# A change to a kernel

A Trainium2 kernel in Tile for eight cores. Each change is traced through the code before it is run; then its result is given, and at the end why.

## The inputs

From the reference program:

~~~python
kernel_name = 'mk_macaron_d1_jaxref_r8_0dc3fc'
~~~

The reference program's inputs, by name, type and shape, before any split over the cores:

~~~text
L0_attn_hidden_states: bfloat16 [16, 256, 128]
L0_attn_Wq: bfloat16 [128, 128]
L0_attn_Wk: bfloat16 [128, 128]
L0_attn_Wv: bfloat16 [128, 128]
L0_attn_Wo: bfloat16 [128, 128]
L0_ffn_gate_w: bfloat16 [8, 128]
L0_ffn_expert_bias: bfloat16 [8]
L0_ffn_w1: bfloat16 [8, 128, 352]
L0_ffn_w2: bfloat16 [8, 352, 128]
L0_ffn_w3: bfloat16 [8, 128, 352]
~~~

## The kernel

This version passes the check below.

~~~python
import numpy as np
import concourse.tile as tile
import concourse.bass as bass
from concourse import mybir
from concourse.masks import make_identity
from concourse.libnrt import PhysicalAddress, logical_to_physical_core_id
from concourse.kernels.custom_comms.operand import get_peer_info
BF = mybir.dt.bfloat16
F32 = mybir.dt.float32
I32 = mybir.dt.int32
ACTF = mybir.ActivationFunctionType
ALU = mybir.AluOpType
AX = mybir.AxisListType
ET = mybir.EngineType
NE, D, HID = 8, 128, 352
KC = (128, 128, 96)
EPS = 1e-5
LNEXP = "natural_log_exp_and_others"
def input_shard_spec():
    return {"L0_attn_hidden_states": (("core_a", "core_b", "hbm"), None, None)}
def constants():
    t = np.zeros((128, 38), np.float32)
    for p in range(128):
        t[p, (p % 32) // 8] = 1.0
        t[p, 4:12] = np.arange(8) - 100
        t[p, 12:20] = 8.0 ** np.arange(8)
        t[p, 20] = p if p < 8 else 0
        for e in range(8):
            t[p, 21 + e] = 1.0 if p < e else (-100.0 if p == e else 0.0)
        t[p, 29] = 1.0
        if p < 8:
            t[p, 30 + p] = p
    return t
def drive(main, side, every=1):
    for _ in main:
        for _ in range(every):
            next(side, None)
    for _ in side:
        pass
def kernel(tc, ins, outs):
    nc = tc.nc
    x_d = ins["L0_attn_hidden_states"]
    out = outs[0]
    V, S, G, T = nc.vector, nc.scalar, nc.gpsimd, nc.tensor
    tab_d = nc.inline_tensor(constants(), name="ctab")
    with tc.sbuf_pool(name="const", bufs=1) as cp, tc.sbuf_pool(name="work", bufs=1) as wp, \
            tc.psum_pool(name="ps", bufs=1, reuse_waits="tile") as pp_, \
            tc.manual_schedule(engines={ET.PE, ET.DVE, ET.Activation}):
        nbufs = {"S": 4, "a": 1, "m": 1, "o": 1, "y": 1}
        turn = [0]
        def bank(shape, dt, tags):
            turn[0] += 1
            tag = tags[turn[0] % len(tags)]
            return pp_.tile(shape, dt, name="ps_" + tag, tag=tag, bufs=nbufs[tag])
        S.preload_act_table_set(LNEXP)
        xb = cp.tile([128, 4, D], BF, name="xb")
        nc.sync.dma_start(out=xb[:].rearrange("p (b c) d -> p b c d", b=2),
                          in_=x_d.rearrange("b (p c) d -> p b c d", c=2))
        gate = cp.tile([8, D], BF, name="gate")
        nc.scalar.dma_start(out=gate[:], in_=ins["L0_ffn_gate_w"][:, :])
        tab = cp.tile([128, 38], F32, name="tab")
        nc.scalar.dma_start(out=tab[:], in_=tab_d[:, :])
        bias = cp.tile([128, NE], BF, name="bias")
        nc.scalar.dma_start(out=bias[:], in_=ins["L0_ffn_expert_bias"].rearrange("(o e) -> o e", o=1).to_broadcast([128, NE]))
        w1 = cp.tile([128, NE, HID], BF, name="w1")
        w3 = cp.tile([128, NE, HID], BF, name="w3")
        w2 = cp.tile([128, NE, 3, D], BF, name="w2")
        for lo, hi_ in ((0, 4), (4, 8)):
            for t, nm in ((w1, "L0_ffn_w1"), (w3, "L0_ffn_w3")):
                nc.sync.dma_start(out=t[:, lo:hi_, :], in_=ins[nm][lo:hi_, :, :].rearrange("e d h -> d e h"))
            nc.sync.dma_start(out=w2[:, lo:hi_, 0:2, :],
                              in_=ins["L0_ffn_w2"][lo:hi_, 0:256, :].rearrange("e (p k) d -> p e k d", k=2))
            nc.sync.dma_start(out=w2[0:96, lo:hi_, 2, :],
                              in_=ins["L0_ffn_w2"][lo:hi_, 256:352, :].rearrange("e p d -> p e d"))
        wqkvo = cp.tile([128, 4, D], BF, name="wqkvo")
        for i, nm in enumerate(("Wq", "Wk", "Wv", "Wo")):
            nc.sync.dma_start(out=wqkvo[:, i, :], in_=ins["L0_attn_" + nm][:, :])
        ident = cp.tile([128, 128], BF, name="ident")
        make_identity(nc, ident[:])
        epst = cp.tile([128, 1], F32, name="epst")
        G.memset(epst[:], EPS)
        cb = cp.tile([128, 38], BF, name="cb")
        G.tensor_copy(cb[:], tab[:])
        hmask = tab[:, 0:4]
        iota = tab[:, 4:12]
        pow8 = tab[:, 12:20]
        ecol = cb[:, 20:21]
        tri = cb[:, 21:29]
        ones = cb[:, 29:30]
        ediag = cb[:, 30:38]
        zero = cp.tile([128, 512], BF, name="zero")
        G.memset(zero[:], 0.0)
        Pm = cp.tile([128, 8], BF, name="Pm")
        us = cp.tile([128, 1], BF, name="us")
        w8 = cp.tile([128, 1], BF, name="w8")
        sT = cp.tile([128, 512], BF, name="sT")
        for t in (Pm, us, w8, sT):
            G.memset(t[:], 0.0)
        vaug = [cp.tile([128, 2, 16, 9], BF, name="vaug%d" % b) for b in range(2)]
        for b in range(2):
            G.memset(vaug[b][:, :, :, 8:9], 1.0)
        gT = cp.tile([128, 2, NE], BF, name="gT")
        gW = cp.tile([128, 2, NE], BF, name="gW")
        x1T = [wp.tile([128, 512], BF, name="x1T%d" % b) for b in range(2)]
        wT = cp.tile([128, 4, D], BF, name="wT")
        hiT = wp.tile([128, 512], BF, name="hiT")
        hb = [wp.tile([128, 512], BF, name="hb%d" % k) for k in range(3)]
        xs = [wp.tile([128, 512], BF, name="xs%d" % i) for i in range(2)]
        ez = wp.tile([128, 4, NE], F32, name="ez")
        mk = wp.tile([128, 4, NE], BF, name="mk")
        wgt = wp.tile([128, 4, NE], BF, name="wgt")
        x1 = [wp.tile([128, 2, D], F32, name="x1_%d" % b) for b in range(2)]
        x2 = [wp.tile([128, 2, D], F32, name="x2_%d" % b) for b in range(2)]
        kT = [wp.tile([128, 256], BF, name="kT%d" % b) for b in range(2)]
        qm = [wp.tile([128, 4, 256], BF, name="qm%d" % b) for b in range(2)]
        mine = [wp.tile([128, 2, D], BF, name="mine%d" % b) for b in range(2)]
        every = [wp.tile([128, 8, 256], BF, name="every%d" % b) for b in range(2)]
        for b in range(2):
            G.memset(every[b][:], 0.0)
        ofin = [None, None]
        idle_bank = [None]
        def warm(n):
            for _ in range(n if idle_bank[0] is not None else 0):
                T.matmul(idle_bank[0][:], lhsT=ident[:], rhs=zero[:], start=True, stop=True, skip_group_check=True)
        def copy(eng):
            return S.copy if eng is S else eng.tensor_copy
        def rsqrt_act(var, n, tag):
            r = wp.tile([128, n], F32, name="rstd", tag=tag + "rs")
            S.activation(r[:], var, ACTF.Ln, bias=epst[:])
            S.activation(r[:], r[:], ACTF.Exp, scale=-0.5)
            return r
        def ln_stats(x, n, tag):
            st = wp.tile([128, n, 6], F32, name="st", tag=tag + "st")
            mv = wp.tile([128, n, 2], F32, name="mv", tag=tag + "mv")
            for c in range(n):
                V.bn_stats(st[:, c, :], x[:, c, :])
            for c in range(n):
                V.bn_aggr(mv[:, c, :], st[:, c, :])
            return mv
        def gate_prep(tags):
            gs = cp.tile([8, 1], F32, name="gs")
            V.tensor_reduce(gs[:], gate[:], axis=AX.X, op=ALU.add)
            V.tensor_scalar(gs[:], gs[:], 1.0 / D, None, op0=ALU.mult)
            gh = cp.tile([8, 2, D], BF, name="gh")
            V.tensor_scalar(gh[:, 0, :], gate[:], gs[:], None, op0=ALU.subtract)
            V.scalar_tensor_tensor(gh[:, 1, :], gate[:], gs[:], gh[:, 0, :], op0=ALU.subtract, op1=ALU.subtract)
            pg = bank([128, 2, NE], BF, tags)
            for i in range(2):
                T.transpose(pg[:, i, :], gh[:, i, :], ident[0:8, 0:8])
            V.tensor_copy(gT[:], pg[:])
        def bc(t, n):
            return t.unsqueeze(2).to_broadcast([128, n, NE])
        def transposes(srcs, dst, tags, ev):
            pt = bank([128, len(srcs) * 128], BF, tags)
            for i, s in enumerate(srcs):
                T.transpose(pt[:, i * 128:(i + 1) * 128], s, ident[:])
            warm(2)
            copy(ev)(dst, pt[:])
        def select(rstd, c0, n, key):
            cs = slice(c0, c0 + n)
            sm = wp.tile([128, n], F32, name="sm", tag=key + "sm")
            V.tensor_reduce(sm[:], ez[:, cs, :], axis=AX.X, op=ALU.add)
            sel = wp.tile([128, n, NE], F32, name="sel", tag=key + "sel")
            for c in range(n):
                V.scalar_tensor_tensor(sel[:, c, :], bias[:], sm[:, c:c + 1], ez[:, c0 + c, :], op0=ALU.mult, op1=ALU.add)
            top = wp.tile([128, n, 8], F32, name="top", tag=key + "top")
            for c in range(n):
                V.max(top[:, c, :], sel[:, c, :])
            V.tensor_tensor(mk[:, cs, :], sel[:], top[:, :, 1:2].to_broadcast([128, n, NE]), op=ALU.is_ge)
            rr = wp.tile([128, n], F32, name="rr", tag=key + "rr")
            V.reciprocal(rr[:], sm[:])
            V.tensor_tensor(rr[:], rr[:], rstd[:], op=ALU.mult)
            return rr
        def weigh(rr, c0, n):
            for c in range(n):
                V.scalar_tensor_tensor(wgt[:, c0 + c, :], ez[:, c0 + c, :], rr[:, c:c + 1], mk[:, c0 + c, :],
                                       op0=ALU.mult, op1=ALU.mult)
        def listing(rr, c0, n, key, tags, ev, res):
            pc = bank([8, 1], F32, tags)
            for c in range(4):
                T.matmul(pc[:], lhsT=mk[:, c, :], rhs=ones, start=c == 0, stop=c == 3)
            warm(1)
            V.tensor_scalar(us[0:8, :], pc[:], 0.5, None, op0=ALU.is_gt)
            weigh(rr, c0, n)
            px = bank([8, 1], F32, tags)
            T.matmul(px[:], lhsT=tri, rhs=us[:], start=True, stop=True)
            ps = bank([8, 512], BF, tags)
            for c in range(4):
                T.transpose(ps[:, c * 128:(c + 1) * 128], wgt[:, c, :], ident[:])
            warm(1)
            junk = wp.tile([8, 8], F32, name="junk", tag=key + "junk")
            with nc.allow_low_precision(reason="powers of eight"):
                V.scalar_tensor_tensor(junk[:], iota[0:8, :], px[:], pow8[0:8, :],
                                       op0=ALU.is_equal, op1=ALU.mult, accum_out=w8[0:8, :])
            V.tensor_scalar(Pm[0:8, :], iota[0:8, :], px[:], None, op0=ALU.is_equal)
            copy(ev)(sT[0:8, :], ps[:])
            pl = bank([1, 16], F32, tags)
            T.matmul(pl[:, 0:1], lhsT=w8[:], rhs=ecol, start=True, stop=True)
            warm(1)
            li = wp.tile([1, 1], I32, name="li", tag=key + "li")
            V.tensor_copy(li[:], pl[:, 0:1])
            res.append(li)
        def first_router(res, tags):
            xT = wp.tile([128, 512], BF, name="xT")
            transposes([xb[:, c, :] for c in range(4)], xT[:], tags, S)
            mv = ln_stats(xb, 4, "r1")
            gate_prep(tags)
            rstd = rsqrt_act(mv[:, :, 1], 4, "r1")
            lg = bank([128, 4, NE], F32, tags)
            for c in range(4):
                for j in range(2):
                    T.matmul(lg[:, c, :], lhsT=xT[:, c * 128:(c + 1) * 128], rhs=gT[:, j, :], start=j == 0, stop=j == 1)
            warm(4)
            m = wp.tile([128, 4], F32, name="m", tag="r1m")
            V.tensor_reduce(m[:], lg[:], axis=AX.X, op=ALU.max)
            z = wp.tile([128, 4, NE], F32, name="z", tag="r1z")
            V.tensor_tensor(z[:], lg[:], bc(m[:], 4), op=ALU.subtract)
            V.tensor_tensor(z[:], z[:], bc(rstd[:], 4), op=ALU.mult)
            hi = wp.tile([128, 4, D], BF, name="hi", tag="r1hi")
            for c in range(4):
                V.tensor_scalar(hi[:, c, :], xb[:, c, :], mv[:, c, 0:1], None, op0=ALU.subtract)
            S.activation(ez[:], z[:], ACTF.Exp)
            S.preload_act_table(ACTF.Silu)
            transposes([hi[:, c, :] for c in range(4)], hiT[:], tags, S)
            listing(select(rstd, 0, 4, "r1"), 0, 4, "r1", tags, S, res)
        def gate_parts(b, tags):
            xh = wp.tile([128, 2, D], BF, name="xh", tag="xh", bufs=2)
            xl = wp.tile([128, 2, D], BF, name="xl", tag="xl", bufs=2)
            G.tensor_copy(xh[:], x1[b][:])
            G.tensor_tensor(xl[:], x1[b][:], xh[:], op=ALU.subtract)
            yield
            transposes([xh[:, 0, :], xh[:, 1, :], xl[:, 0, :], xl[:, 1, :]], x1T[b][:], tags, V)
        def gate_through_wo(tags):
            pg = bank([128, NE], F32, tags)
            for j in range(2):
                T.matmul(pg[:], lhsT=wqkvo[:, 3, :], rhs=gT[:, j, :], start=j == 0, stop=j == 1)
            V.tensor_copy(gW[:, 0, :], pg[:])
            V.tensor_tensor(gW[:, 1, :], pg[:], gW[:, 0, :], op=ALU.subtract)
        def second(b, tags, ev, res, then_silu):
            key = "s%d" % b
            o = ofin[b]
            rl = wp.tile([128, 2, 16, 1], F32, name="rl", tag="rl", bufs=2)
            V.reciprocal(rl[:], o[:, :, :, 8:9])
            ao = wp.tile([128, 2, 16, 8], BF, name="ao", tag="ao", bufs=2)
            V.tensor_tensor(ao[:].rearrange("p a h d -> p (a h) d"), o[:].rearrange("p a h d -> p (a h) d")[:, :, 0:8],
                            rl[:].rearrange("p a h d -> p (a h) d").to_broadcast([128, 32, 8]), op=ALU.mult)
            yield
            aoT = wp.tile([128, 256], BF, name="aoT", tag="aoT", bufs=2)
            transposes([ao[:, sc, :, :].rearrange("p h d -> p (h d)") for sc in range(2)], aoT[:], tags, ev)
            yield
            py = bank([128, 2, D], F32, tags)
            for sc in range(2):
                T.matmul(py[:, sc, :], lhsT=aoT[:, sc * 128:(sc + 1) * 128], rhs=wT[:, 3, :], start=True, stop=True)
            lg = bank([128, 2, NE], F32, ["y"])
            for c in range(2):
                xh, xl, at = (t[:, o_ + c * 128:o_ + (c + 1) * 128] for t, o_ in ((x1T[b], 0), (x1T[b], 256), (aoT, 0)))
                terms = [(xh, gT, 0), (xh, gT, 1), (xl, gT, 0), (at, gW, 0), (at, gW, 1)]
                for i, (l, g, j) in enumerate(terms):
                    T.matmul(lg[:, c, :], lhsT=l, rhs=g[:, j, :], start=i == 0, stop=i == 4)
            warm(4)
            V.tensor_tensor(x2[b][:], py[:], x1[b][:], op=ALU.add)
            mv = ln_stats(x2[b], 2, key)
            yield
            rstd = rsqrt_act(mv[:, :, 1], 2, key)
            m = wp.tile([128, 2], F32, name="m", tag=key + "m")
            V.tensor_reduce(m[:], lg[:], axis=AX.X, op=ALU.max)
            z = wp.tile([128, 2, NE], F32, name="z", tag=key + "z")
            V.tensor_tensor(z[:], lg[:], bc(m[:], 2), op=ALU.subtract)
            hi = wp.tile([128, 2, D], BF, name="hi", tag=key + "hi")
            if then_silu:
                V.tensor_tensor(z[:], z[:], bc(rstd[:], 2), op=ALU.mult)
            for c in range(2):
                V.tensor_scalar(hi[:, c, :], x2[b][:, c, :], mv[:, c, 0:1], None, op0=ALU.subtract)
            if not then_silu:
                yield
                V.tensor_tensor(z[:], z[:], bc(rstd[:], 2), op=ALU.mult)
                yield
            S.activation(ez[:, 2 * b:2 * b + 2, :], z[:], ACTF.Exp)
            if then_silu:
                S.preload_act_table(ACTF.Silu)
            pt = bank([128, 256], BF, tags)
            for c in range(2):
                T.transpose(pt[:, c * 128:(c + 1) * 128], hi[:, c, :], ident[:])
            warm(4)
            yield
            rr = select(rstd, 2 * b, 2, key)
            if then_silu:
                copy(ev)(hiT[:, b * 256:(b + 1) * 256], pt[:])
                listing(rr, 2, 2, key, tags, S, res)
            else:
                yield
                copy(ev)(hiT[:, b * 256:(b + 1) * 256], pt[:])
                weigh(rr, 0, 2)
        why = "expert numbers and their count, made on chip from one-hot rows"
        def ffn(li, tags, yout):
            def scaled(i):
                sb = bank([128, 512], F32, tags)
                T.matmul(sb[:], lhsT=Pm[:, i:i + 1].to_broadcast([128, 128]), rhs=sT[:], start=True, stop=True)
                if i:
                    sc = wp.tile([128, 512], BF, name="sc", tag="sc", bufs=2)
                    S.copy(sc[:], sb[:])
                    return sc
                return sb
            def scale(i, sb):
                V.tensor_tensor(xs[i % 2][:], hiT[:], sb[:], op=ALU.mult)
            scale(0, scaled(0))
            W = nc.values_load(li[0:1, 0:1], engines=[ET.PE, ET.DVE, ET.Activation], min_val=0, max_val=8 ** 8 - 1,
                               skip_runtime_bounds_check_because=why)
            ids = [(W >> (3 * i)) & 7 for i in range(8)]
            y = bank([128, 4, D], F32, ["y"])
            yout.append(y)
            def mm2(e, k, first):
                M = KC[k]
                for c in range(4):
                    T.matmul(y[:, c, :], lhsT=hb[k][0:M, c * 128:(c + 1) * 128],
                             rhs=w2[0:M, bass.ds(e, 1), k, :].rearrange("p o d -> p (o d)"),
                             start=first and k == 0 and c == 0, stop=True, skip_group_check=True)
            def block(i):
                sb = None
                for k in range(3):
                    M = KC[k]
                    pair = tuple(bank([128, 512], F32, tags) for _ in range(2))
                    for dst, w in zip(pair, (w1, w3)):
                        wk = w[:, bass.ds(ids[i], 1), k:256:2] if k < 2 else w[:, bass.ds(ids[i], 1), 256:352]
                        T.matmul(dst[0:M, :], lhsT=wk.rearrange("p o d -> p (o d)"), rhs=xs[i % 2][:], start=True, stop=True)
                    sl = wp.tile([128, 512], BF, name="sl", tag="sl", bufs=3)
                    S.activation(sl[0:M, :], pair[0][0:M, :], ACTF.Silu)
                    if k == 0 and i < 7:
                        sb = scaled(i + 1)
                    if i > 0:
                        mm2(ids[i - 1], k, i == 1)
                    if k == 1 and i < 7:
                        scale(i + 1, sb)
                    V.tensor_tensor(hb[k][0:M, :], sl[0:M, :], pair[1][0:M, :], op=ALU.mult)
                    yield
            def deep(i):
                with tc.If(W > 8 ** i - 1, preferred_fallthrough_block=False) as c:
                    for _ in block(i):
                        pass
                    if i < 7:
                        deep(i + 1)
                    else:
                        for k in range(3):
                            mm2(ids[7], k, False)
                with c.Else():
                    for k in range(3):
                        mm2(ids[i - 1], k, False)
            yield
            yield from block(0)
            yield from block(1)
            yield from block(2)
            deep(3)
        def prep(b, y, tags, idle):
            V.scalar_tensor_tensor(x1[b][:], y[:, 2 * b:2 * b + 2, :], 0.5, xb[:, 2 * b:2 * b + 2, :], op0=ALU.mult, op1=ALU.add)
            mv = ln_stats(x1[b], 2, "at%d" % b)
            yield
            rstd = rsqrt_act(mv[:, :, 1], 2, "at%d" % b)
            yield
            xn = wp.tile([128, 2, D], BF, name="xn", tag="xn", bufs=2)
            for c in range(2):
                V.tensor_scalar(xn[:, c, :], x1[b][:, c, :], mv[:, c, 0:1], rstd[:, c:c + 1], op0=ALU.subtract, op1=ALU.mult)
            yield
            xnT = wp.tile([128, 256], BF, name="xnT", tag="xnT", bufs=2)
            transposes([xn[:, 0, :], xn[:, 1, :]], xnT[:], tags, S if idle else V)
            yield
            pq = bank([128, 256], F32, tags)
            pk = bank([128, 256], F32, tags)
            T.matmul(pq[:], lhsT=wT[:, 0, :], rhs=xnT[:], start=True, stop=True)
            T.matmul(pk[:], lhsT=wT[:, 1, :], rhs=xnT[:], start=True, stop=True)
            qT = wp.tile([128, 256], BF, name="qT", tag="qT", bufs=2)
            V.tensor_copy(qT[:], pq[:])
            copy(S if idle else V)(kT[b][:], pk[:])
            if not idle:
                yield
            for j in range(4):
                V.tensor_scalar(qm[b][:, j, :], qT[:], hmask[:, j:j + 1], None, op0=ALU.mult)
            yield
            pv = bank([128, 2, D], F32, tags)
            for c in range(2):
                T.matmul(pv[:, c, :], lhsT=xnT[:, c * 128:(c + 1) * 128], rhs=wT[:, 2, :], start=True, stop=True)
            V.tensor_copy(vaug[b][:, :, :, 0:8], pv[:].rearrange("p c (h d) -> p c h d", d=8))
        def attn():
            tiles = [(b, n, tci, gi) for b in range(2) for n in range(4) for tci in range(2) for gi in range(2)]
            sps, pts = {}, {}
            def score(t):
                b, n, tci, gi = tiles[t]
                g = n % 2 * 2 + gi
                r = slice(32 * g, 32 * g + 32)
                sps[t] = bank([128, 2, 256], F32, ["S"])
                T.matmul(sps[t][:], lhsT=kT[b][r, tci * 128: tci * 128 + 128],
                         rhs=qm[b][r, n // 2 * 2:n // 2 * 2 + 2, :], start=True, stop=True)
            def pv(b, n, q):
                gi, jj = q // 2, q % 2
                h = 4 * (n % 2 * 2 + gi) + 2 * (n // 2) + jj
                first = n == 0 and q == 0
                if first:
                    ofin[b] = bank([128, 2, 16, 9], F32, ["o"])
                o = ofin[b]
                for sc in range(2):
                    for tci in range(2):
                        T.matmul(o[:, sc, h, :], lhsT=pts[b, n, tci, gi][:, jj, sc * 128:(sc + 1) * 128],
                                 rhs=vaug[b][:, tci, h, :], start=first and sc == 0 and tci == 0,
                                 stop=tci == 1, skip_group_check=True)
            for t in range(4):
                score(t)
            yield
            for t in range(32):
                b, n, tci, gi = tiles[t]
                pe = wp.tile([128, 2, 256], BF, name="pe", tag="pe", bufs=12)
                S.activation(pe[:], sps[t][:], ACTF.Exp, scale=float(1 / np.sqrt(8)))
                pts[tiles[t]] = pe
                if t % 2:
                    for u in (t + 3, t + 4):
                        if u < 32:
                            score(u)
                    if t % 16 >= 4:
                        for u in (t - 5, t - 4):
                            pv(u // 16, u % 16 // 4, u % 4)
                if t == 15 or t == 31:
                    for u in range(t - 3, t + 1):
                        pv(b, 3, u % 4)
                yield
        def chain(*gens):
            for g in gens:
                yield from g
        def step(g, n=1):
            for _ in range(n):
                next(g, None)
        wide = ["S", "S", "S", "S", "a", "m", "o"]
        busy = ["m", "a"]
        r1 = []
        idle_bank[0] = bank([128, 512], F32, ["y"])
        warm(2)
        first_router(r1, ["m", "o", "S"])
        idle_bank[0] = None
        ys = []
        f0 = ffn(r1[0], wide, ys)
        step(f0, 7)
        pw = bank([128, 512], BF, ["o"])
        for i in range(4):
            T.transpose(pw[:, i * 128:(i + 1) * 128], wqkvo[:, i, :], ident[:])
        S.copy(wT[:], pw[:])
        gate_through_wo(["m"])
        step(f0, 99)
        S.preload_act_table_set(LNEXP)
        at = attn()
        p0 = prep(0, ys[0], ["m", "o", "a"], True)
        p1 = chain(prep(1, ys[0], busy, False), gate_parts(1, busy))
        g0 = gate_parts(0, busy)
        r2 = []
        step(p0, 3)
        step(p1)
        step(p0, 2)
        step(at)
        step(p0, 9)
        step(at, 3)
        step(p1)
        step(at, 2)
        step(g0)
        for _ in range(6):
            step(p1)
            step(at, 1)
        step(g0)
        step(p1, 9)
        step(at, 5)
        s0 = second(0, busy, V, r2, False)
        for n in (2, 1, 3, 1, 1, 1, 2, 1, 1, 1):
            step(s0)
            step(at, n)
        ys, ys2 = [], []
        step(at, 99)
        step(s0, 99)
        idle_bank[0] = bank([128, 512], F32, ["S"])
        warm(2)
        s1 = second(1, ["m", "o", "a"], V, r2, True)
        step(s1, 99)
        idle_bank[0] = None
        f1 = ffn(r2[0], wide, ys2)
        step(f1, 99)
        for b in range(2):
            V.scalar_tensor_tensor(mine[b][:], ys2[0][:, 2 * b:2 * b + 2, :], 0.5, x2[b][:], op0=ALU.mult, op1=ALU.add)
        ov = out.rearrange("(r b) (p c) d -> b r p c d", b=2, c=2)
        with tc.collective(replica_groups=[list(range(8))], shared_outs=[e[:] for e in every], sems=2) as cc:
            for arm in tc.SwitchCoreId([ET.Pool]):
                me = arm.logical % 8
                first = arm.logical - me
                chip = [PhysicalAddress.from_phys(logical_to_physical_core_id(first + r, arm.node_id_4),
                                                  node_id=arm.node_id_4) for r in range(8)]
                to = get_peer_info(chip[me], chip[0])
                for b in range(2):
                    cc.remote_dma(every[b][:, me, :], mine[b][:].rearrange("p c d -> p (c d)"), remote_sem=cc.sems[b],
                                  pid=chip[0].pnc, routing_id=chip[0].rid, dma_engine_mask=to.peer_dma_mask)
                if me == 0:
                    n = sum(bin(get_peer_info(c, chip[0]).peer_dma_mask).count("1") for c in chip)
                    for b in range(2):
                        cc.wait_inc(cc.sems[b], n, acquire=[every[b][:]])
        for b in range(2):
            ev_ = every[b][:].rearrange("p r (c d) -> p r c d", c=2)
            for h, eng in enumerate((nc.sync, S)):
                eng.dma_start(out=ov[b, 4 * h:4 * h + 4].rearrange("r p c d -> p r (c d)"),
                              in_=ev_[:, 4 * h:4 * h + 4].rearrange("p r c d -> p r (c d)"))
~~~

## The check

Each version is built for the chip and then run in the instruction-level simulator with its race detector on. The run must end, and the outputs must be finite and agree with the reference within bounds. A version can fail by a data race, a semaphore race, a deadlock, NaN or inf, wrong values, a read of memory that it has not written, or a refusal by the build. The simulator fills memory that was never written with NaN and refuses most reads of bytes that still belong to an earlier tile. Tile gives a tile its slot at its first write; tiles of one tag take their slots in the order in which the code first writes them, while other ready work may be reordered; a deadlock over slots is found when the kernel is built. The race detector takes semaphore waits and drains, with what follows from them, as order. Queue order serves between TensorE's matmuls and transposes, except in the row-tile case below; on another engine it does not order a compute instruction's write after an earlier compute instruction's read, whatever the distance. It also counts as data races, when nothing orders them, two engines on one PSUM bank and 32-partition quadrant, reads included; two matmuls from different row tiles of one tiling mode into one bank and quadrant; and two Pool instructions in which different Q7 cores both read or both write the same 16 partitions, the cores being counted from each operand's start partition. A wait on an engine's compute instruction covers its earlier compute instructions. Most reads of SBUF or PSUM bytes last written under another tensor's name are refused, padding included.

## Change 1, to the kernel above

~~~diff
--- before.py
+++ after.py
@@ -19,7 +19,7 @@
 def input_shard_spec():
     return {"L0_attn_hidden_states": (("core_a", "core_b", "hbm"), None, None)}
 def constants():
-    t = np.zeros((128, 38), np.float32)
+    t = np.zeros((128, 39), np.float32)
     for p in range(128):
         t[p, (p % 32) // 8] = 1.0
         t[p, 4:12] = np.arange(8) - 100
@@ -28,6 +28,7 @@
         for e in range(8):
             t[p, 21 + e] = 1.0 if p < e else (-100.0 if p == e else 0.0)
         t[p, 29] = 1.0
+        t[p, 38] = 2.0 ** 24
         if p < 8:
             t[p, 30 + p] = p
     return t
@@ -58,7 +59,7 @@
                           in_=x_d.rearrange("b (p c) d -> p b c d", c=2))
         gate = cp.tile([8, D], BF, name="gate")
         nc.scalar.dma_start(out=gate[:], in_=ins["L0_ffn_gate_w"][:, :])
-        tab = cp.tile([128, 38], F32, name="tab")
+        tab = cp.tile([128, 39], F32, name="tab")
         nc.scalar.dma_start(out=tab[:], in_=tab_d[:, :])
         bias = cp.tile([128, NE], BF, name="bias")
         nc.scalar.dma_start(out=bias[:], in_=ins["L0_ffn_expert_bias"].rearrange("(o e) -> o e", o=1).to_broadcast([128, NE]))
@@ -79,7 +80,7 @@
         make_identity(nc, ident[:])
         epst = cp.tile([128, 1], F32, name="epst")
         G.memset(epst[:], EPS)
-        cb = cp.tile([128, 38], BF, name="cb")
+        cb = cp.tile([128, 39], BF, name="cb")
         G.tensor_copy(cb[:], tab[:])
         hmask = tab[:, 0:4]
         iota = tab[:, 4:12]
@@ -88,6 +89,7 @@
         tri = cb[:, 21:29]
         ones = cb[:, 29:30]
         ediag = cb[:, 30:38]
+        huge = cb[:, 38:39]
         zero = cp.tile([128, 512], BF, name="zero")
         G.memset(zero[:], 0.0)
         Pm = cp.tile([128, 8], BF, name="Pm")
@@ -118,6 +120,7 @@
         for b in range(2):
             G.memset(every[b][:], 0.0)
         ofin = [None, None]
+        unsafe = [None, None]
         idle_bank = [None]
         def warm(n):
             for _ in range(n if idle_bank[0] is not None else 0):
@@ -195,10 +198,12 @@
             V.tensor_scalar(Pm[0:8, :], iota[0:8, :], px[:], None, op0=ALU.is_equal)
             copy(ev)(sT[0:8, :], ps[:])
             pl = bank([1, 16], F32, tags)
-            T.matmul(pl[:, 0:1], lhsT=w8[:], rhs=ecol, start=True, stop=True)
+            T.matmul(pl[:, 0:1], lhsT=w8[:], rhs=ecol, start=True, stop=unsafe[0] is None)
+            for b in range(2 if unsafe[0] is not None else 0):
+                T.matmul(pl[:, 0:1], lhsT=unsafe[b][:], rhs=huge, start=False, stop=b == 1)
             warm(1)
             li = wp.tile([1, 1], I32, name="li", tag=key + "li")
-            V.tensor_copy(li[:], pl[:, 0:1])
+            V.tensor_scalar(li[:], pl[:, 0:1], 2.0 ** 25, None, op0=ALU.min)
             res.append(li)
         def first_router(res, tags):
             xT = wp.tile([128, 512], BF, name="xT")
@@ -236,11 +241,19 @@
                 T.matmul(pg[:], lhsT=wqkvo[:, 3, :], rhs=gT[:, j, :], start=j == 0, stop=j == 1)
             V.tensor_copy(gW[:, 0, :], pg[:])
             V.tensor_tensor(gW[:, 1, :], pg[:], gW[:, 0, :], op=ALU.subtract)
-        def second(b, tags, ev, res, then_silu):
+        def second(b, tags, ev, res, then_silu, guard=True):
             key = "s%d" % b
             o = ofin[b]
             rl = wp.tile([128, 2, 16, 1], F32, name="rl", tag="rl", bufs=2)
             V.reciprocal(rl[:], o[:, :, :, 8:9])
+            if guard:
+                cl = wp.tile([128, 2, 16, 1], F32, name="cl", tag="cl")
+                G.tensor_scalar(cl[:], rl[:], 1e-30, 1e20, op0=ALU.max, op1=ALU.min)
+                G.tensor_tensor(cl[:], cl[:], rl[:], op=ALU.subtract)
+                G.tensor_scalar(cl[:], cl[:], 0.0, None, op0=ALU.not_equal)
+                unsafe[b] = wp.tile([128, 1], BF, name="unsafe%d" % b)
+                with nc.allow_low_precision(reason="zero or one"):
+                    G.tensor_reduce(unsafe[b][:], cl[:].rearrange("p a h d -> p (a h d)"), axis=AX.X, op=ALU.max)
             ao = wp.tile([128, 2, 16, 8], BF, name="ao", tag="ao", bufs=2)
             V.tensor_tensor(ao[:].rearrange("p a h d -> p (a h) d"), o[:].rearrange("p a h d -> p (a h) d")[:, :, 0:8],
                             rl[:].rearrange("p a h d -> p (a h) d").to_broadcast([128, 32, 8]), op=ALU.mult)
@@ -292,10 +305,11 @@
                 copy(ev)(hiT[:, b * 256:(b + 1) * 256], pt[:])
                 weigh(rr, 0, 2)
         why = "expert numbers and their count, made on chip from one-hot rows"
-        def ffn(li, tags, yout):
+        def ffn(li, tags, yout, otherwise=None):
+            pick = Pm if li is not None else ident
             def scaled(i):
                 sb = bank([128, 512], F32, tags)
-                T.matmul(sb[:], lhsT=Pm[:, i:i + 1].to_broadcast([128, 128]), rhs=sT[:], start=True, stop=True)
+                T.matmul(sb[:], lhsT=pick[:, i:i + 1].to_broadcast([128, 128]), rhs=sT[:], start=True, stop=True)
                 if i:
                     sc = wp.tile([128, 512], BF, name="sc", tag="sc", bufs=2)
                     S.copy(sc[:], sb[:])
@@ -304,11 +318,14 @@
             def scale(i, sb):
                 V.tensor_tensor(xs[i % 2][:], hiT[:], sb[:], op=ALU.mult)
             scale(0, scaled(0))
-            W = nc.values_load(li[0:1, 0:1], engines=[ET.PE, ET.DVE, ET.Activation], min_val=0, max_val=8 ** 8 - 1,
-                               skip_runtime_bounds_check_because=why)
-            ids = [(W >> (3 * i)) & 7 for i in range(8)]
-            y = bank([128, 4, D], F32, ["y"])
-            yout.append(y)
+            if li is not None:
+                W = nc.values_load(li[0:1, 0:1], engines=[ET.PE, ET.DVE, ET.Activation], min_val=0, max_val=2 ** 25,
+                                   skip_runtime_bounds_check_because=why)
+                ids = [(W >> (3 * i)) & 7 for i in range(8)]
+                yout.append(bank([128, 4, D], F32, ["y"]))
+            else:
+                ids = list(range(8))
+            y = yout[0]
             def mm2(e, k, first):
                 M = KC[k]
                 for c in range(4):
@@ -342,6 +359,9 @@
                     else:
                         for k in range(3):
                             mm2(ids[7], k, False)
+                        if otherwise is not None:
+                            with tc.If(W > 8 ** 8 - 1, preferred_fallthrough_block=False):
+                                otherwise()
                 with c.Else():
                     for k in range(3):
                         mm2(ids[i - 1], k, False)
@@ -349,7 +369,13 @@
             yield from block(0)
             yield from block(1)
             yield from block(2)
-            deep(3)
+            if li is not None:
+                deep(3)
+            else:
+                for i in range(3, 8):
+                    yield from block(i)
+                for k in range(3):
+                    mm2(7, k, False)
         def prep(b, y, tags, idle):
             V.scalar_tensor_tensor(x1[b][:], y[:, 2 * b:2 * b + 2, :], 0.5, xb[:, 2 * b:2 * b + 2, :], op0=ALU.mult, op1=ALU.add)
             mv = ln_stats(x1[b], 2, "at%d" % b)
@@ -420,6 +446,28 @@
                     for u in range(t - 3, t + 1):
                         pv(b, 3, u % 4)
                 yield
+        def attn_with_max(b):
+            ofin[b] = o = bank([128, 2, 16, 9], F32, ["o"])
+            first = True
+            for g in range(4):
+                r = slice(32 * g, 32 * g + 32)
+                for j in range(4):
+                    for sc in range(2):
+                        ss = slice(sc * 128, sc * 128 + 128)
+                        s_ = bank([128, 256], F32, ["S"])
+                        T.matmul(s_[:], lhsT=qm[b][r, j, ss], rhs=kT[b][r, :], start=True, stop=True)
+                        top = wp.tile([128, 1], F32, name="rowmax", tag="rowmax", bufs=2)
+                        V.tensor_reduce(top[:], s_[:], axis=AX.X, op=ALU.max)
+                        V.tensor_scalar(top[:], top[:], -float(1 / np.sqrt(8)), None, op0=ALU.mult)
+                        p_ = wp.tile([128, 256], BF, name="prow", tag="prow", bufs=2)
+                        S.activation(p_[:], s_[:], ACTF.Exp, scale=float(1 / np.sqrt(8)), bias=top[:])
+                        pT = wp.tile([128, 256], BF, name="pT", tag="pT", bufs=2)
+                        transposes([p_[:, 0:128], p_[:, 128:256]], pT[:], ["m", "a"], V)
+                        for tci in range(2):
+                            T.matmul(o[:, sc, 4 * g + j, :], lhsT=pT[:, tci * 128:(tci + 1) * 128],
+                                     rhs=vaug[b][:, tci, 4 * g + j, :], start=first, stop=tci == 1,
+                                     skip_group_check=True)
+                            first = False
         def chain(*gens):
             for g in gens:
                 yield from g
@@ -475,11 +523,21 @@
         s1 = second(1, ["m", "o", "a"], V, r2, True)
         step(s1, 99)
         idle_bank[0] = None
-        f1 = ffn(r2[0], wide, ys2)
+        def from_attention():
+            S.preload_act_table_set(LNEXP)
+            for b in range(2):
+                attn_with_max(b)
+                for _ in second(b, ["m", "a"], V, [], b == 1, False):
+                    pass
+            for _ in ffn(None, wide, ys2):
+                pass
+        f1 = ffn(r2[0], wide, ys2, from_attention)
         step(f1, 99)
         for b in range(2):
             V.scalar_tensor_tensor(mine[b][:], ys2[0][:, 2 * b:2 * b + 2, :], 0.5, x2[b][:], op0=ALU.mult, op1=ALU.add)
         ov = out.rearrange("(r b) (p c) d -> b r p c d", b=2, c=2)
+        for b in range(2):
+            (nc.sync, S)[b].dma_start(out=ov[b, 0], in_=mine[b][:])
         with tc.collective(replica_groups=[list(range(8))], shared_outs=[e[:] for e in every], sems=2) as cc:
             for arm in tc.SwitchCoreId([ET.Pool]):
                 me = arm.logical % 8
@@ -487,15 +545,16 @@
                 chip = [PhysicalAddress.from_phys(logical_to_physical_core_id(first + r, arm.node_id_4),
                                                   node_id=arm.node_id_4) for r in range(8)]
                 to = get_peer_info(chip[me], chip[0])
-                for b in range(2):
+                for b in range(2 if me else 0):
                     cc.remote_dma(every[b][:, me, :], mine[b][:].rearrange("p c d -> p (c d)"), remote_sem=cc.sems[b],
                                   pid=chip[0].pnc, routing_id=chip[0].rid, dma_engine_mask=to.peer_dma_mask)
                 if me == 0:
-                    n = sum(bin(get_peer_info(c, chip[0]).peer_dma_mask).count("1") for c in chip)
+                    n = sum(bin(get_peer_info(c, chip[0]).peer_dma_mask).count("1") for c in chip[1:])
                     for b in range(2):
                         cc.wait_inc(cc.sems[b], n, acquire=[every[b][:]])
         for b in range(2):
             ev_ = every[b][:].rearrange("p r (c d) -> p r c d", c=2)
             for h, eng in enumerate((nc.sync, S)):
-                eng.dma_start(out=ov[b, 4 * h:4 * h + 4].rearrange("r p c d -> p r (c d)"),
-                              in_=ev_[:, 4 * h:4 * h + 4].rearrange("p r c d -> p r (c d)"))
+                lo, hi_ = ((1, 4), (4, 8))[h]
+                eng.dma_start(out=ov[b, lo:hi_].rearrange("r p c d -> p r (c d)"),
+                              in_=ev_[:, lo:hi_].rearrange("p r c d -> p r (c d)"))
~~~

### Trace

1. The hunks in the diff's order:
 - `constants()`, `tab`, `cb`: 38 columns become 39; column 38 is 2**24, named `huge` (bf16 view of `cb`).
 - `unsafe = [None, None]`: a Python list for two later [128,1] bf16 tiles.
 - `listing`: two extra accumulating matmuls into `pl`; the copy to `li` becomes a `min` with 2**25.
 - `second`: new parameter `guard`; four Pool instructions on `cl` (tag `cl`, one buffer) and `unsafe%d`.
 - `ffn`: `li` may be None; `pick` is `Pm` or `ident`; the `y` tile is allocated only when `li` is given, else `yout[0]` is taken; a new inner `tc.If` calls `otherwise`.
 - `attn_with_max(b)`: PSUM tags o, S, m, a; work tags `rowmax`, `prow`, `pT`.
 - `from_attention`: runs `attn_with_max`, `second(..., False)` and `ffn(None, wide, ys2)` inside that If.
 - Output: `mine` goes to `ov[b, 0]` directly; core 0 no longer sends; the count uses `chip[1:]`; the later stores skip row 0.

2. Constants. `tab` is loaded whole from `tab_d` with shape [128, 39] on both sides, and `G.tensor_copy(cb[:], tab[:])` writes all 39 columns. 2**24 is a power of two, so it is exact in bf16. The old slices keep their indices. This place closes.

3. Does the guard read something Pool may not touch? `V.reciprocal(rl[:], o[:, :, :, 8:9])` reads PSUM on VectorE, and Pool reads only `rl` and `cl`, both in SBUF. The Trainium skill bars GpSimd from PSUM only. Each core works on its own 16 partitions, since all operands start at partition 0, so no core reads another's partitions. `cl` has one buffer and is used for b = 0 and b = 1; the second use follows the release of the first. For ordinary scores a row sum lies far inside 1e-20..1e30, so the clamp returns `rl`, the difference is 0 and `unsafe` is 0. The Trainium skill does not say whether Pool takes every ALU operation used here; that stays an unprinted point.

4. `listing`. In `first_router`, `unsafe[0] is None`, so `stop=True` and the loop range is 0: the old instruction. In `second(1, ..., True)` both entries are set, because `unsafe[1]` is assigned near the top of the same call. The group is start, middle, stop on `pl[:, 0:1]`, with K = 128 and one column; the matmuls are consecutive on TensorE. The sum is the list plus 2**24 times 0. The list is at most 8**8 - 1 = 2**24 - 1, exact in fp32, and the min with 2**25 leaves it. The value in `li` is right.

5. Register range. `max_val=2 ** 25`, with `ids = (W >> (3*i)) & 7`. For W = 2**25 and i = 7 the shift gives 16 and the mask gives 0. For i = 0 the mask already had to bound a wide value before the change. The index stays 0..7.

6. Engines inside the new If. `attn_with_max` uses `T`, `V`, `S`; `second` with `guard=False` issues no Pool work; `ffn(None)` uses the same three, and `W` was loaded on exactly those. No DMA is inside. This closes.

7. PSUM slots inside `from_attention`. The dictionary is `nbufs = {"S": 4, "a": 1, "m": 1, "o": 1, "y": 1}`, eight banks in all.
 - `attn_with_max`: `o` holds tag o. The 32 score tiles per b cycle through the four S slots, each read by the reduce and the activation and then released. `transposes` alternates m and a, each evacuated by VectorE at once. Is tag o free? The outer `ffn` used o through `wide` for pair and scale tiles, whose readers are all earlier in the code. It is free.
 - `second(b, ["m", "a"], ...)`: `o` is read by the reciprocal and the multiply; `aoT` takes m or a; `py` takes the other. Then `lg = bank([128, 2, NE], F32, ["y"])`. Tag y has one slot. Who holds it at that point?

8. Following tag y. In the outer call `ffn(r2[0], wide, ys2, from_attention)`, the line `yout.append(bank([128, 4, D], F32, ["y"]))` makes `ys2[0]`. Its first write is `mm2(ids[0], 0, True)` in `block(1)`, which gives it the slot. Blocks 2 to 7 and `mm2(ids[7], k, False)` go on writing it. Then `otherwise()` is traced. There `second(0, ...)` writes `lg[:, c, :]`, the first write of a second tile of tag y. The slot can be given only after `ys2[0]` is released, and its release depends on every access to it.

9. Which accesses to `ys2[0]` come later? At least two kinds. `ffn(None, wide, ys2)` does not allocate: `y = yout[0]` is the same `ys2[0]`, and its `mm2` writes it again from `block(1)` on. After the If, `V.scalar_tensor_tensor(mine[b][:], ys2[0][:, 2 * b:2 * b + 2, :], ...)` reads it for b = 0 and 1. Both follow the `lg` matmuls in the code.

10. Can the order turn round? TensorE, VectorE and ScalarE are under `tc.manual_schedule`, so the matmuls into `lg` stand before the later `mm2` matmuls on TensorE. The dependence through data closes too: `lg` feeds `z`, `ez`, `select`, `weigh` and `wgt`; `listing` transposes `wgt` into `sT`, which the inner `ffn` uses to scale `xs` before any `mm2`. The reads for `mine` are outside the If, and the If is one unit. So `lg` waits for the release of `ys2[0]`, and that release waits for instructions behind `lg`.

11. Does the branch not being taken at run time save it? The slots are assigned while the kernel is built, for both outcomes; the check's text says that a deadlock over slots is found at the build. Did the main path have the same conflict? There `second(0)` and `second(1)` run after `prep` has read `ys[0]` for the last time and before `ys2[0]` exists, so tag y is free each time. Only the fallback path overlaps.

12. Fallback numbers, briefly. `ident[:, i:i+1]` picks row i of `sT`, the weights of expert i, so all eight experts are summed with zero weight for the unselected ones. The first inner `mm2` has `start=True`, which clears the bank's bits. Arithmetic is sound, were it ever scheduled.

13. Output path. `mine[b]` and `ov[b, 0]` both are [128, 2, D]. The later stores cover rows 1..3 and 4..7, so no row is written twice. The seven senders are the cores 1 to 7, and n sums `chip[1:]`, which matches `range(2 if me else 0)`. `every` rows are zeroed beforehand, so other cores read defined bytes. Nothing fails here.

14. Weighing. The Pool operations are a small open point for the build. The conflict over the single slot of tag y holds on every schedule: `lg` in the fallback's `second` needs the bank of `ys2[0]`, which is still to be written by the inner `ffn` and read for `mine`. The forecast is a slot deadlock found when the kernel is built.

Verdict before the run: it deadlocks (chance of passing: 4 in 100).

### Result

The version was refused by the build.

~~~text
AssertionError: tensor_scalar on nc.gpsimd: op0=not_equal and op1=bypass must each be one of bypass, add, subtract, mult, max, min, is_equal, is_gt, is_ge, is_le, is_lt, the Pool engine's TENSOR_SCALAR op set (neuron-cc: NCC_IXCG966 "Instruction engine check failed (Pool)"; a bit-vector op pair is a Vector-engine-only form there, NCC_IBIR766). not_equal and the bit-vector ops run on nc.vector.tensor_scalar; divide, pow, mod and abs_max on neither engine's tensor_scalar
~~~

## Trying a fix

The message refuses a tensor_scalar on nc.gpsimd whose op0 is not_equal; op1 is bypass because the call passes None. The only such line is the third instruction that the change added under `if guard:` in `second`, `G.tensor_scalar(cl[:], cl[:], 0.0, None, op0=ALU.not_equal)`. The clamp's max and min stand in the printed Pool set. A repair can form the same zero-or-one flag on an engine that takes not_equal; the message names nc.vector. The free-axis maximum moves there too, because VectorE already runs such reductions and Pool's acceptance is not shown. Steps 8 to 10 also hold: the fallback's `lg` needs the one y slot that `ys2[0]` keeps. That build fault is mended by giving this `lg` an S bank.

~~~diff
--- before.py
+++ after.py
@@ -251,8 +251,8 @@
                 G.tensor_scalar(cl[:], rl[:], 1e-30, 1e20, op0=ALU.max, op1=ALU.min)
                 G.tensor_tensor(cl[:], cl[:], rl[:], op=ALU.subtract)
-                G.tensor_scalar(cl[:], cl[:], 0.0, None, op0=ALU.not_equal)
+                V.tensor_scalar(cl[:], cl[:], 0.0, None, op0=ALU.not_equal)
                 unsafe[b] = wp.tile([128, 1], BF, name="unsafe%d" % b)
                 with nc.allow_low_precision(reason="zero or one"):
-                    G.tensor_reduce(unsafe[b][:], cl[:].rearrange("p a h d -> p (a h d)"), axis=AX.X, op=ALU.max)
+                    V.tensor_reduce(unsafe[b][:], cl[:].rearrange("p a h d -> p (a h d)"), axis=AX.X, op=ALU.max)
             ao = wp.tile([128, 2, 16, 8], BF, name="ao", tag="ao", bufs=2)
             V.tensor_tensor(ao[:].rearrange("p a h d -> p (a h) d"), o[:].rearrange("p a h d -> p (a h) d")[:, :, 0:8],
@@ -265,5 +265,5 @@
             for sc in range(2):
                 T.matmul(py[:, sc, :], lhsT=aoT[:, sc * 128:(sc + 1) * 128], rhs=wT[:, 3, :], start=True, stop=True)
-            lg = bank([128, 2, NE], F32, ["y"])
+            lg = bank([128, 2, NE], F32, ["y"] if guard else ["S"])
             for c in range(2):
                 xh, xl, at = (t[:, o_ + c * 128:o_ + (c + 1) * 128] for t, o_ in ((x1T[b], 0), (x1T[b], 256), (aoT, 0)))
~~~

VectorE takes not_equal, and its wait for Pool closes no cycle, since Pool needs only the earlier reciprocal. In the fallback all score tiles have been read before `lg` takes an S bank, so the four slots suffice and `ys2[0]` keeps tag y. The PSUM total stays at eight banks. Open risks are the table loads and tile releases inside the nested If, and the collective in which core 0 no longer sends. Chance of passing: 68 in 100.

The patched version was refused by the build.

~~~text
ValueError: After the barrier signal I-2918 (kernel.py:541), a core can reach the end of the program without waiting for the barrier (by arm 4 of any switch_core_id). On that path, issue one of the tc.collective's transfers or signals, or call its wait_entry_barrier.
~~~

### A second try, on top of the first

The first fault is gone and another that it hid now shows: the build no longer names not_equal, and reports no slot deadlock. The new message says that after a barrier signal a core can reach the end without waiting for the collective's barrier. The change's `for b in range(2 if me else 0):` leaves the arm with `me == 0` without a `cc.remote_dma`, and its `cc.wait_inc` only declares a count. The message names arm 4; that its core has `me == 0` is likely, since every arm with another `me` sends twice. A repair must give that path a transfer, a signal or `wait_entry_barrier`, whose required `synchronizes` value is printed nowhere. So the faulty line goes back to two sends, and `n` must again sum over `chip`, since core 0's own sends count too.

~~~diff
--- before.py
+++ after.py
@@ -546,9 +546,9 @@
                                                   node_id=arm.node_id_4) for r in range(8)]
                 to = get_peer_info(chip[me], chip[0])
-                for b in range(2 if me else 0):
+                for b in range(2):
                     cc.remote_dma(every[b][:, me, :], mine[b][:].rearrange("p c d -> p (c d)"), remote_sem=cc.sems[b],
                                   pid=chip[0].pnc, routing_id=chip[0].rid, dma_engine_mask=to.peer_dma_mask)
                 if me == 0:
-                    n = sum(bin(get_peer_info(c, chip[0]).peer_dma_mask).count("1") for c in chip[1:])
+                    n = sum(bin(get_peer_info(c, chip[0]).peer_dma_mask).count("1") for c in chip)
                     for b in range(2):
                         cc.wait_inc(cc.sems[b], n, acquire=[every[b][:]])
~~~

Every arm now issues two transfers, so each path waits for the barrier, and `n` again counts all eight senders, as in the version that passes. Core 0's copy lands in row 0 of `every`, which no later store reads; `ov[b, 0]` still comes straight from `mine`, and both transfers only read `mine`. The guard and its fallback stay. What remains open is a fault in the simulator, where no version with this change has run yet. Chance of passing: 84 in 100.

The patched version passed the check.

The patch cures the refusals for the check; it was not run on a chip. The fallback's values, which step 12 calls sound, stay unproven. Whether the moved `V.tensor_reduce` and the `lg` hunk were needed stays unproven too, since no run tested either alone. Core 0's not sending is given up; a barrier wait in its arm was another place. "Pool needs only the earlier reciprocal" is false: for b = 1 it also waits for VectorE's reads of the single `cl` buffer.

## Why change 1 failed

Pool's `tensor_scalar` takes only the operations in the set that the build's message prints; both operations of a call are tested, and the bypass is allowed. `second(0, busy, V, r2, False)` takes the default `guard=True`, so the refusal comes on the main path, before the fallback is traced. Before the change no `tensor_scalar` stood on Pool at all.

The second run adds a rule: after a collective's barrier signal, every path to the end of the program, so also the path through each arm, has to issue one of the collective's transfers or signals, or wait for the barrier itself. Before the change, `for b in range(2):` gave each arm two sends, core 0 included. A declared wait count does not serve: it is none of the collective's transfers or signals, nor its `wait_entry_barrier`.

For tag y the rule is that of slots: with one buffer, a second tile cannot be first written while later code still uses the first. No run reported this deadlock: the first refusal came before the fallback was traced, and the first patch then moved `lg`.

On a chip. The build refuses this version, so no program exists and nothing reaches a chip.

The trace in hindsight. Step 3 had the line's block in hand and left Pool's operations as "an unprinted point". It checked memory and partitions but not the operations one by one. `not_equal` is used nowhere else in the printed kernel, on any engine, while `is_equal` is; that marked it as the operation to doubt, though the printed code does not hold the list itself.

Step 13 ends with "Nothing fails here." It counts the senders and the rows rightly, but does not ask what core 0's arm still issues for the collective. The second run refused exactly that.

Steps 8 to 11 name a deadlock over the single slot of tag y. Their reasoning holds, but no run shows it. Step 14 called the Pool operations a small open point, and the verdict forecast the deadlock; the refusal of the operation came first.

Step 7 is wrong that `transposes` alternates m and a in `attn_with_max`: `bank` advances `turn[0]` on every call, and each pass calls it once for the score tile and once for the transpose. The transpose therefore falls on the same one of the two tags throughout one call. The result does not turn on that. In the patched version the same step's question about `lg` is settled by an S bank.

To carry over. When a change adds `tensor_scalar` on Pool, check each of `op0` and `op1` against the Pool set that this message lists, in which `not_equal` is missing, and rank such a refusal before a fault found later in the build. When a change takes the sends out of one arm of a collective, check that the path through that arm still waits for the barrier, in the arm or elsewhere after the barrier signal.
